# A change to a kernel

A Trainium2 kernel in raw Bass for eight cores. Each change is traced through the code before it is run; then its result is given, and at the end why.

## The inputs

From the reference program:

~~~python
kernel_name = 'mk_adaln_d1_jaxref_r4_1a2336'
~~~

The reference program's inputs, by name, type and shape, before any split over the cores:

~~~text
L0_attn_x: float32 [32, 512, 256]
L0_attn_Wq: float32 [256, 256]
L0_attn_bq: float32 [256]
L0_attn_Wk: float32 [256, 256]
L0_attn_bk: float32 [256]
L0_attn_Wv: float32 [256, 256]
L0_attn_bv: float32 [256]
L0_attn_Wq2: float32 [256, 256]
L0_attn_bq2: float32 [256]
L0_attn_Wk2: float32 [256, 256]
L0_attn_bk2: float32 [256]
L0_attn_Wv2: float32 [256, 256]
L0_attn_bv2: float32 [256]
L0_attn_Wo: float32 [256, 256]
L0_attn_bo: float32 [256]
L0_attn_gamma: float32 [256]
L0_attn_beta: float32 [256]
L0_ffn_w_gate: float32 [704, 256]
L0_ffn_w_up: float32 [704, 256]
L0_ffn_w_down: float32 [256, 704]
L0_c: float32 [32, 256]
L0_wmod: float32 [256, 1536]
~~~

## The kernel

This version passes the check below. Parts that the changes do not touch are left out, as marked.

~~~python
from contextlib import ExitStack
import concourse.bass as bass
from concourse import mybir
F32 = mybir.dt.float32
F32R = mybir.dt.float32r
ALU = mybir.AluOpType
ACT = mybir.ActivationFunctionType
AX = mybir.AxisListType
P = 128
EPS_BLOCK_LN = 1e-5
EPS_ATTN_LN = 1e-3
EPS_QK = 1e-6
# ... lines 13 to 18 left out
MIN_MAX = FP4_MAX * MIN_SCALE
ROUND_K = 2.0 ** 22 - 2.0
# ... lines 21 to 28 stand in the diff
        y_stats:0:0 y_stats:0:1 project_qk:1:0 x1_stats:0:0 project_qk:1:1 modulate:0:0 project_qk:1:2 project_qk:1:3
        modulate:0:1 x_fit:0:0 shift:1:0 shift:1:1 x1_stats:0:1 shift:1:2 x_fill:0:0 shift:1:3 x_fit:0:1 modulate:0:2
        modulate:0:3 x_fit:0:2 x_fill:0:1 stats:2:0 h_fit:0:0.- h_fill:0:0.- x_fill:0:2 y_stats:1:0 y_stats:1:1
# ... lines 32 to 39 left out
        modulate:3:1 y_stats:3:1 h_fit:2:2.- x_fit:3:1 h_fill:2:2.- x1_stats:3:1 x_fill:3:1 h_fit:2:3.- modulate:3:2
        modulate:3:3 h_fill:2:3.- residual:2:0 residual:2:1 x_fit:3:3 h_fit:3:0.- x_fill:3:3 h_fill:3:0.- h_fit:3:1.-
        residual:2:2 h_fill:3:1.- residual:2:3 h_fit:3:2.- residual:3:0 h_fill:3:2.- h_fit:3:3.0 h_fit:3:3.1
# ... lines 43 to 72 stand in the diff
        split_qk_row_low w_max:0:3 w_grid:0:1 set_gates w_scale:0:3 project_qk:0:0 w_invert:0:3 project_qk:0:1
        w_step:0:2 project_qk:0:2 sum_heads:0:1 set_rows project_qk:0:3 set_v split_rows set_bv states:0:0 sum_heads:0:3
        guard_qk:0:0 invert_qk:0:0 fold_v:0:0 fold_v_low:0:0 w_step:0:3 w_grid:0:2 attend:0:0 attend:0:1 stats:1:0
# ... lines 76 to 108 left out
        h_step:3:1.- gate_up:3:2.0 h_grid:3:1.- residual:2:3 gate_up:3:2.1 h_max:3:2.- h_scale:3:2.- h_invert:3:2.-
        turn_tail:3.1:3.3 residual:3:0 h_step:3:2.- h_grid:3:2.- gate_up:3:3.0 h_max:3:3.0 h_scale:3:3.0 h_invert:3:3.0
        gate_up:3:3.1 h_max:3:3.1 h_scale:3:3.1 h_step:3:3.0 h_invert:3:3.1 h_grid:3:3.0 residual:3:1 h_step:3:3.1
# ... lines 112 to 138 stand in the diff
    NB, L, D = x.shape
    T = L // P
    KC = D // P
    GC = gate_up_raw.shape[1] // D
    I = GC * P // 2
# ... lines 144 to 150 left out
    DTAIL = I - (DC - 1) * P
# ... lines 152 to 160 stand in the diff
        def sem(name):
# ... lines 162 to 165 left out
        sel = sb("sel", [P, NB, P], F32R)
        head_mask = sb("head_mask", [P, P])
# ... lines 168 to 174 stand in the diff
        wvT = sb("wvT", [P, KC, D])
# ... lines 176 to 178 left out
        x_in = sb("x_in", [P, T, D])
# ... lines 180 to 214 left out
        gate_s = tmp("gate_s", [NB, 2, D])
# ... lines 216 to 231 stand in the diff
        xq_m = sb("xq_m", [P, 2, XB])
# ... lines 233 to 251 left out
        hq_a = sb("hq_a", [P, I])
# ... lines 253 to 259 stand in the diff
        dn_x, dn_v, dn_a = (tmp(n, [P, NDN]) for n in ("dn_x", "dn_v", "dn_a"))
        set_up.close()
# ... lines 262 to 270 stand in the diff
        qk_bank = bank[2:4]
        qk_banks = [bank[n] for n in (2, 3, 0, 1)]
        g_bank, u_bank, q_bank, d_bank = bank[4], bank[5], bank[6], bank[7]
        LOADS = ["c", "mod_first", "qk", "vec_cols", "vec_rows", "mod_rest", "v", "wo", "gate_up_0", "gate_up_1",
                 "gate_up_2", "down"]
        loaded = {n: sem("loaded_" + n) for n in LOADS}
# ... lines 277 to 290 stand in the diff
            hq_a_ready hq_t_ready hq_g_ready hq_ready hqT_mm hqT_ready tail_h_ready dn_mm f_o_ready out_ready
            stored_0 stored_1""".split()
        S = {n: sem(n) for n in names}
        block = ctx.enter_context(nc.Block())
        def reached(eng, name, b, per, k, back=0):
            value = b * per + (k + 1 - back)
            if value > 0:
                eng.wait_ge(S[name], value)
# ... lines 299 to 324 left out
        def spread(ap):
            return ap.unsqueeze(2).broadcast_to([ap.shape[0], ap.shape[1], FP4_BLOCK])
# ... lines 327 to 344 left out
        def run(engine, steps):
            def number(word):
                if "." in word:
                    return tuple(number(part) for part in word.split("."))
                return None if word == "-" else int(word)
            for entry in ORDER[engine].split():
                name, *which = entry.split(":")
# ... lines 352 to 358 stand in the diff
            def fetch(name, dst, src):
                names = "bcd"[:len(dst.shape) - 1]
                flat = dst.rearrange(f"p {' '.join(names)} -> p ({' '.join(names)})") if len(names) > 1 else dst
                sp.dma_start(flat, src).then_inc(loaded[name], 16)
# ... lines 363 to 369 left out
            sp.dma_start(x_in[:], x_v[0]).then_inc(S["x_loaded"], 16)
# ... lines 371 to 378 left out
            def load(b):
                reached(sp, "norm1_ready", b, T, T - 1, T)
                reached(sp, "xb_ready", b, T, T - 1, T)
                sp.dma_start(x_in[:], x_v[b]).then_inc(S["x_loaded"], 16)
# ... lines 383 to 388 stand in the diff
                elif t % 2 == 1:
                    tiles = slice(t - 1, t + 1)
                else:
# ... lines 392 to 398 stand in the diff
        def _(pool):
# ... lines 400 to 404 left out
            def normaliser(b, n, ve, nm, rstd, nmr, groups, k):
# ... lines 406 to 412 left out
                pool.tensor_tensor(nmr[:, cols], nm[:, cols], rstd[:, cols], ALU.mult).then_inc(S[f"nmr{n}_ready"], 1)
# ... lines 414 to 437 left out
            def set_rows(*_):
                pool.wait_ge(loaded["vec_rows"], 16)
                pool.wait_ge(U["ga_ready"], 1)
                for n, w in enumerate((gamma, beta)):
                    pool.tensor_tensor(rows_f[:, R_G + n * D:R_G + (n + 1) * D], gates[:, 0], w,
                                       ALU.mult).then_inc(U["g_rows_ready"], 1)
            def w_fit(_, piece):
                v, w = (piece_of(a, d, piece) for a, d in ((gu_v, dn_v), (gu_x, dn_x)))
                pool.wait_ge(U["w_r_ready"], piece + 1)
                pool.tensor_tensor(blocks(v), blocks(w), spread(w_r[:, piece_blocks(piece)]),
                                   ALU.mult).then_inc(U["w_v_ready"], 1)
            def w_fill(_, piece):
                q, g = (piece_of(a, d, piece) for a, d in ((gu_a, dn_a), (gu_v, dn_v)))
                pool.wait_ge(U["w_g_ready"], piece + 1)
                pool.tensor_tensor(blocks(q), blocks(g), spread(w_s[:, piece_blocks(piece)]),
                                   ALU.mult).then_inc(U["w_q_ready"], 1)
            def y_stats(b, pair):
                cols = slice(2 * pair, 2 * pair + 2)
                reached(pool, "ve2_ready", b, 2, pair)
                reached(pool, "x1_ready", b, T, 2 * pair + 1, T)
                pool.tensor_tensor(rstd2[:, cols], ve2[:, cols], half_neg[:, cols],
                                   ALU.pow).then_inc(S["rstd2_ready"], 1)
# ... lines 460 to 483 stand in the diff
                reached(pool, "xq_t_ready", b, T, t, 2)
                reached(pool, "xq_a_ready", b, T, t, 2)
                pool.tensor_tensor(tile_blocks(xq_v[:, s]), tile_blocks(h2[:, x_tiles(b, t)]), tile_spread(xq_r[:, s]),
                                   ALU.mult).then_inc(S["xq_v_ready"], x_count(b))
            def x_fill(b, t):
# ... lines 489 to 491 left out
                pool.tensor_tensor(tile_blocks(xq[:, s]), tile_blocks(xq_g[:, s]), tile_spread(xq_ds[:, s]),
                                   ALU.mult).then_inc(S["xq_ready"], x_count(b))
            def h_fit(b, k):
# ... lines 495 to 498 left out
                pool.tensor_tensor(blocks(hq_v[:, t % 2, c]), blocks(hh[:, t % 2, c]), spread(hq_r[:, t % 2, g]),
                                   ALU.mult).then_inc(S["hq_v_ready"], 1)
# ... lines 501 to 506 left out
            def residual(b, t):
# ... lines 508 to 517 left out
        def _(act):
# ... lines 519 to 527 left out
            def stats_join(b, _):
                moments(b, 1, mv1, ve1, nm1, eps_ln[:, 0:1], 1, 0)
            def y_join(b, pair):
# ... lines 531 to 535 left out
            def x1_join(b, pair):
# ... lines 537 to 540 left out
            def set_qk(*_):
                for k in range(KC):
                    act.wait_ge(U["wqk_mm"], k + 1)
                    act.activation(wqk[0][:, k], bank[5 + k][:], ACT.Copy).then_inc(U["wqk_hi_ready"], 1)
            def set_rows(*_):
                act.wait_ge(U["mod_row_mm"], 1)
                act.activation(gate_s[:, 0], bank[4][0:NB, 0:D], ACT.Copy).then_inc(U["gate_in_ready"], 1)
                act.activation(gates[:, 0], bank[4][0:NB, 0:D], ACT.Abs, scale=2.0).then_inc(U["gate_in_ready"], 1)
                act.activation(rows_f[:, R_LN + D:R_LN + 2 * D], bank[4][0:NB, D:2 * D],
                               ACT.Copy).then_inc(U["sb_row_ready"], 1)
                act.wait_ge(U["mod_row_mm"], 2)
                act.activation(gate_s[:, 1], bank[5][0:NB, D:2 * D], ACT.Copy).then_inc(U["gate_in_ready"], 1)
                act.activation(gates[:, 1], bank[5][0:NB, D:2 * D], ACT.Abs, scale=2.0).then_inc(U["gate_in_ready"], 1)
            def set_v(*_):
                act.wait_ge(U["wvT_mm"], 1)
                act.activation(wvT[:], bank[7][:].rearrange("p (c k) -> p c k", c=KC),
# ... lines 557 to 567 stand in the diff
                act.activation(a, v, ACT.Abs, scale=ROUND_K).then_inc(U["w_a_ready"], 1)
            def w_turn(_, unit):
# ... lines 570 to 581 stand in the diff
                act.activation(xn[:, t], x_in[:, t], ACT.Identity, bias=nmr1[:, t:t + 1],
                               scale=rstd1[:, t:t + 1]).then_inc(S["norm1_ready"], 1)
            def turn_h(b, _):
# ... lines 585 to 591 left out
            def project_qk(b, t):
# ... lines 593 to 595 left out
            def spread_r(b, _):
                reached(act, "qks_r_ready", b, 1, 0)
                reached(act, "hT_mm", b, 1, 0)
                act.activation(r_sp[:].rearrange("p t (h e) -> p (t h) e", e=HEAD),
                               spread(qks_r[:].rearrange("p t h -> p (t h)")),
                               ACT.Copy).then_inc(S["r_sp_ready"], 1)
            def turn_r(b, _):
                reached(act, "o_ready", b, KC, KC - 1, KC)
                for n in range(KC):
                    reached(act, "rT_mm", b, KC, n)
                    act.activation(rT[:, n], tr_bank[n][:], ACT.Copy).then_inc(S["rT_ready"], 1)
            def fold_v(b, _):
                reached(act, "wvs_mm", b, 1, 0)
                reached(act, "o_mm", b, KC, KC - 1, KC)
                act.activation(wvs[0][:], qk_bank[1][:].rearrange("p (k e) -> p k e", k=KC),
                               ACT.Copy).then_inc(S["wvs_hi_ready"], 1)
            def modulate(b, t):
                reached(act, "nmr3_ready", b, 2, t // 2)
# ... lines 614 to 640 stand in the diff
                reached(act, "xq_g_ready", b, T, t, 2)
                act.activation(xq_a[:, s], xq_v[:, s], ACT.Abs, scale=ROUND_K).then_inc(S["xq_a_ready"], x_count(b))
            def turn_tail(hidden, x):
# ... lines 644 to 647 left out
                if hidden:
                    b, t = hidden
                    reached(act, "dn_mm", b, 2 * T, 2 * t, 4)
                    act.activation(tailH[:, t % 2], turned_[:, 0:KC], ACT.Copy).then_inc(S["tail_h_ready"], 1)
                if x:
                    b, t = x
                    reached(act, "up_mm", b, 2 * T, 2 * t + 1, 4)
                    act.activation(tailT[0][:, t % 2], turned_[:, KC:], ACT.Copy).then_inc(S["tail_hi_ready"], 1)
# ... lines 656 to 661 left out
            def h_size(b, k):
# ... lines 663 to 666 left out
            def turn_hidden(b, t):
                reached(act, "hqT_mm", b, T, t)
                reached(act, "dn_mm", b, 2 * T, 2 * t + 1, 4)
                act.activation(hqT[:, t % 2], q_bank[:].rearrange("p (k r) -> p k r", r=P),
# ... lines 671 to 678 stand in the diff
        @block.vector
        def _(dve):
# ... lines 681 to 688 left out
            def stats(b, _):
                dve.wait_ge(S["x_loaded"], (b + 1) * 16)
                reached(dve, "mv1_ready", b, T, T - 1, T)
                for t in range(T):
                    dve.bn_stats(stat1[:, t], x_in[:, t]).then_inc(S["bn1_ready"], 1)
            def stats_means(b, _):
                means(b, 1, stat1, mv1, 1, 0)
            def set_c(*_):
                dve.wait_ge(U["c_th_ready"], 1)
                dve.scalar_tensor_tensor(c_u[:], c_th[:], 1.0, c_in[:], ALU.add, ALU.mult).then_inc(U["c_u_ready"], 1)
# ... lines 699 to 730 left out
            def set_rows(*_):
# ... lines 732 to 735 left out
                dve.tensor_tensor(rows_f[:, R_YB:R_YB + D], bank[6][0:NB, 0:D], b_o, ALU.add).then_inc(U["yb_row_ready"], 1)
            def set_gates(*_):
                dve.wait_ge(U["gate_in_ready"], 4)
                dve.tensor_scalar(gate_s[:], gate_s[:], 0.0, -0.5, ALU.is_ge, ALU.add).then_inc(U["gate_sign_ready"], 1)
                dve.wait_ge(U["gate_sign_ready"], 1)
                dve.scalar_tensor_tensor(rows_f[:, R_LN + 2 * D:], gates[:, 1], 0.5, gate_s[:, 1], ALU.max,
                                         ALU.mult).then_inc(U["gb_row_ready"], 1)
                dve.scalar_tensor_tensor(gates[:, 0], gates[:, 0], 0.5, gate_s[:, 0], ALU.max,
                                         ALU.mult).then_inc(U["ga_ready"], 1)
            def set_v(*_):
                for j in range(KC):
                    dve.wait_ge(U["t_v_mm"], 1)
                    dve.tensor_scalar(t_v[:, j], bank[4][:, j * NB:(j + 1) * NB], bv[:, j:j + 1], None,
                                      ALU.add).then_inc(U["t_v_ready"], 1)
            def set_bv(*_):
                for e in range(KC):
                    dve.wait_ge(U["bvT_mm"], 1)
                    dve.tensor_scalar(bvT[:, e], bank[4][:, (KC + e) * NB:(KC + e + 1) * NB], bv2[:, e:e + 1], None,
# ... lines 754 to 760 stand in the diff
                dve.wait_ge(loaded["down" if piece == DOWN else f"gate_up_{piece}"], 16)
                dve.tensor_reduce(out=w_m[:, groups_], in_=blocks(piece_of(gu_x, dn_x, piece)), axis=AX.X, op=ALU.max,
                                  apply_absolute_value=True).then_inc(U["w_m_ready"], 1)
            def w_scale(_, piece):
                groups_ = piece_blocks(piece)
                dve.wait_ge(U["w_m_ready"], piece + 1)
                dve.tensor_scalar(w_d[:, groups_], w_m[:, groups_], *SCALE_DOWN, ALU.mult, ALU.min).then_inc(U["w_d_ready"], 1)
                dve.tensor_scalar(w_s[:, groups_], w_m[:, groups_], *SCALE, ALU.mult, ALU.min).then_inc(U["w_s_ready"], 1)
# ... lines 769 to 772 left out
            def w_step(_, piece):
                t, a, v = (piece_of(g, d, piece) for g, d in ((gu_x, dn_x), (gu_a, dn_a), (gu_v, dn_v)))
                dve.wait_ge(U["w_a_ready"], piece + 1)
                dve.scalar_tensor_tensor(t, a, ROUND_MIN, v, ALU.max, ALU.subtract).then_inc(U["w_t_ready"], 1)
# ... lines 777 to 781 left out
            def w_turn(_, unit):
# ... lines 783 to 785 left out
            def turn_h(b, _):
# ... lines 787 to 796 left out
            def project_qk(b, t):
# ... lines 798 to 810 left out
            def states(b, _):
# ... lines 812 to 817 left out
            def fold_v(b, _):
                reached(dve, "bvs_mm", b, 1, 0)
                dve.tensor_copy(bvs[:], qk_bank[0][:, KC * P:KC * P + KC]).then_inc(S["bvs_ready"], 1)
            def fold_v_low(b, _):
                reached(dve, "wvs_hi_ready", b, 1, 0)
                dve.tensor_tensor(wvs[1][:], qk_bank[1][:].rearrange("p (k e) -> p k e", k=KC),
                                  wvs[0][:].bitcast(F32), ALU.subtract).then_inc(S["wvs_lo_ready"], 1)
            def attend(b, n):
# ... lines 826 to 829 left out
                dve.scalar_tensor_tensor(oT_f[:, n], tr_bank[n][:], bvs[:, n:n + 1], rT[:, n], ALU.add,
                                         ALU.mult).then_inc(S["o_ready"], 1)
# ... lines 832 to 837 left out
                    dve.bn_stats(stat2[:, t], y[t % 2]).then_inc(S["bn2_ready"], 1)
# ... lines 839 to 850 stand in the diff
                reached(dve, "norm3_ready", b, T, tiles[1], T)
                reached(dve, "kept", b, 1, 0, 1)
                for t in tiles:
                    reached(dve, "u_ready", b, T, t)
                    reached(dve, "xb_ready", b, T, t)
                    dve.scalar_tensor_tensor(x1[:, t], y_u[:, t], rstd2[:, t:t + 1], xb[:, t], ALU.mult,
                                             ALU.add).then_inc(S["x1_ready"], 1)
            def x1_stats(b, pair):
                tiles = (2 * pair, 2 * pair + 1)
                reached(dve, "mv3_ready", b, T, tiles[1], T)
                for t in tiles:
                    reached(dve, "x1_ready", b, T, t)
                    dve.bn_stats(stat3[:, t], x1[:, t]).then_inc(S["bn3_ready"], 1)
# ... lines 864 to 914 left out
            def h_scale(b, k):
# ... lines 916 to 919 left out
                dve.tensor_scalar(hq_ds[:, t % 2, g], hq_m[:, g], MIN_MAX, SCALE_DOWN[0], ALU.max,
                                  ALU.mult).then_inc(S["hq_ds_ready"], 1)
# ... lines 922 to 926 left out
            def h_step(b, k):
# ... lines 928 to 930 left out
                dve.scalar_tensor_tensor(hq_t[:, c], hq_a[:, c], ROUND_MIN, hq_v[:, t % 2, c], ALU.max,
                                         ALU.subtract).then_inc(S["hq_t_ready"], 1)
            def h_grid(b, k):
                t, c = k[0], h_cols(k)
                h_reached(dve, "hq_t_ready", b, k)
                dve.scalar_tensor_tensor(hq_g[:, c], hq_a[:, c], ROUND_MIN, hq_t[:, c], ALU.max,
                                         ALU.subtract).then_inc(S["hq_g_ready"], 1)
            def residual(b, t):
# ... lines 939 to 945 stand in the diff
                w_turn=w_turn, stats=stats, turn_h=turn_h, project_qk=project_qk,
                sum_heads=sum_heads, invert_qk=invert_qk, states=states, fold_v=fold_v, fold_v_low=fold_v_low,
                attend=attend, y_gain=y_gain, y_add=y_add, y_stats=y_stats, x1_stats=x1_stats,
# ... lines 949 to 954 left out
        def _(pe):
# ... lines 956 to 1002 left out
            def set_v(*_):
# ... lines 1004 to 1015 left out
            def set_bv(*_):
# ... lines 1017 to 1021 left out
            def w_turn(_, unit):
                pe.wait_ge(U["w_q_ready"], min(unit, DOWN) + 1)
                if unit == 0:
                    pe.wait_ge(U["cb_row_ready"], 1)
                    pe.wait_ge(U["gate_in_ready"], 4)
                    pe.wait_ge(U["bvT_ready"], KC)
                elif unit == 1:
                    pe.wait_ge(U["yb_row_ready"], 1)
                    pe.wait_ge(U["wvT_ready"], 1)
# ... lines 1031 to 1035 left out
                for n, (dst, _) in enumerate(turned(unit)):
# ... lines 1037 to 1041 left out
                    else:
                        j = 2 * (unit - DOWN) + n
                        for k in range(KC):
                            first = k * I + min(j * P, I - P)
# ... lines 1046 to 1059 stand in the diff
                        pe.wait_ge(U["consts_ready"], 1)
                    for k in range(KC):
                        last = pe.transpose(tr_bank[k][:, t * P:(t + 1) * P], xn[:, t, k * P:(k + 1) * P], ident[:])
                last.then_inc(S["hT_mm"], 1)
            def project_qk(b, t):
# ... lines 1065 to 1080 left out
            def states(b, _):
# ... lines 1082 to 1085 left out
                last.then_inc(S["s_mm"], 1)
# ... lines 1087 to 1093 stand in the diff
                    last.then_inc(S["rT_mm"], 1)
            def fold_v(b, _):
                reached(pe, "s_ready", b, 1, 0)
                if b == 0:
                    pe.wait_ge(U["wvT_ready"], 1)
                    pe.wait_ge(U["bvT_ready"], KC)
# ... lines 1100 to 1108 left out
            def attend(b, n):
# ... lines 1110 to 1115 left out
                group(tr_bank[n][:], pairs).then_inc(S["o_mm"], 1)
            def project_o(b, t):
# ... lines 1118 to 1128 left out
                        pe.matmul(y[:, k * P:(k + 1) * P], part[:, k, tile], identr[:], start=False, stop=False,
                                  skip_group_check=True)
# ... lines 1131 to 1140 stand in the diff
                b, per, k, *back = event
# ... lines 1142 to 1176 left out
            def turn_hidden(b, t):
# ... lines 1178 to 1187 left out
            def down(b, th_):
# ... lines 1189 to 1194 left out
                for j in range(DH) if h == 0 else range(DH, DC):
                    a = hqT[:, t % 2, j] if h == 0 else tailH[:, t % 2, j - DH]
                    last = pe.matmul(d_bank[:, 0:D], a, wdn[:, j], start=j == DH, stop=j == DH - 1)
# ... lines 1198 to 1205 stand in the diff
    import numpy as np
# ... lines 1207 to 1240 left out
~~~

## The check

Each version is built for the chip and then run in the instruction-level simulator with its race detector on. The run must end, and the outputs must be finite and agree with the reference within bounds. A version can fail by a data race, a semaphore race, a deadlock, NaN or inf, wrong values, a read of memory that it has not written, or a refusal by the build. The simulator fills memory that was never written with NaN and refuses most reads of bytes that still belong to an earlier tile.

## Change 1, to the kernel above

~~~diff
--- before.py
+++ after.py
@@ -21,8 +21,8 @@
 ROUND_MIN = 2.0 ** 22 + 2.0
 ORDER = {
     "sync": """
-        shift:0:3 shift:1:3 shift:2:3 residual:0:3 residual:0:1 residual:1:3 residual:1:1 residual:2:3 residual:2:1
-        residual:3:2 residual:3:1 residual:3:3""",
+        store_rows spread:0:0 spread:1:0 spread_gb shift:0:3 shift:1:3 spread:2:0 shift:2:3 spread:3:0 residual:0:3
+        residual:0:1 residual:1:3 residual:1:1 residual:2:3 residual:2:1 residual:3:2 residual:3:1 residual:3:3""",
     "gpsimd": """
         w_fit:0:0 stats:0:0 w_fit:0:1 w_fill:0:0 w_fit:0:2 set_rows project_qk:0:0 project_qk:0:1 w_fit:0:3
         project_qk:0:2 project_qk:0:3 w_fill:0:1 shift:0:0 shift:0:1 shift:0:2 shift:0:3 stats:1:0 w_fill:0:2 w_fill:0:3
@@ -43,30 +43,30 @@
         h_fill:3:3.0 h_fill:3:3.1 residual:3:1 residual:3:2 residual:3:3""",
     "scalar": """
         set_c w_size:0:0 stats_join:0:0 norm:0:0 norm:0:1 set_qk norm:0:2 norm:0:3 w_size:0:1 turn_h:0:0 set_rows
-        project_qk:0:0 w_size:0:2 project_qk:0:1 project_qk:0:2 project_qk:0:3 split_rows set_v w_size:0:3 spread_g:0:0
-        spread_r:0:0 fold_v:0:0 turn_r:0:0 w_turn:0:0 stats_join:1:0 w_turn:0:1 spread_ln:0:0 norm:1:0 norm:1:1 norm:1:2
-        norm:1:3 turn_h:1:0 y_join:0:0 w_turn:0:2 w_turn:0:3 y_join:0:1 project_qk:1:0 project_qk:1:1 x1_join:0:0
-        modulate:0:0 project_qk:1:2 project_qk:1:3 keep:0:0 modulate:0:1 w_turn:0:4 x1_join:0:1 spread_g:1:0
-        spread_r:1:0 x_size:0:0 fold_v:1:0 turn_r:1:0 keep_late:0:0 turn_tail:-:0.0 modulate:0:2 modulate:0:3 x_size:0:1
-        gate_up:0:0.0 w_turn:0:5 gate_up:0:0.1 stats_join:2:0 x_size:0:2 spread_ln:1:0 norm:2:0 turn_tail:-:0.1 norm:2:1
-        norm:2:2 norm:2:3 h_size:0:0.- gate_up:0:1.0 turn_h:2:0 gate_up:0:1.1 y_join:1:0 y_join:1:1 turn_hidden:0:0
-        project_qk:2:0 project_qk:2:1 turn_tail:0.0:0.2 h_size:0:1.- project_qk:2:2 x1_join:1:0 project_qk:2:3
-        gate_up:0:2.0 modulate:1:0 x_size:0:3 modulate:1:1 gate_up:0:2.1 turn_hidden:0:1 spread_g:2:0 turn_tail:0.1:0.3
-        x1_join:1:1 fold_v:2:0 h_size:0:2.- spread_r:2:0 gate_up:0:3.0 modulate:1:2 x_size:1:1 turn_r:2:0 gate_up:0:3.1
-        turn_hidden:0:2 modulate:1:3 turn_tail:0.2:1.0 gate_up:1:0.0 h_size:0:3.- gate_up:1:0.1 keep:1:0 turn_hidden:0:3
-        stats_join:3:0 spread_ln:2:0 y_join:2:0 turn_tail:0.3:1.1 norm:3:0 norm:3:1 h_size:1:0.- norm:3:2 gate_up:1:1.0
-        norm:3:3 y_join:2:1 turn_h:3:0 x_size:1:3 gate_up:1:1.1 turn_hidden:1:0 project_qk:3:0 turn_tail:1.0:1.2
-        project_qk:3:1 h_size:1:1.- x1_join:2:0 project_qk:3:2 modulate:2:0 project_qk:3:3 gate_up:1:2.0 turn_hidden:1:1
-        modulate:2:1 gate_up:1:2.1 x1_join:2:1 turn_tail:1.1:1.3 spread_r:3:0 spread_g:3:0 modulate:2:2 h_size:1:2.-
-        gate_up:1:3.0 modulate:2:3 x_size:2:1 fold_v:3:0 keep_late:1:0 turn_r:3:0 gate_up:1:3.1 turn_hidden:1:2
-        turn_tail:1.2:2.0 h_size:1:3.- gate_up:2:0.0 gate_up:2:0.1 turn_hidden:1:3 keep:2:0 turn_tail:1.3:2.1 x_size:2:3
-        gate_up:2:1.0 y_join:3:0 h_size:2:0.- gate_up:2:1.1 turn_hidden:2:0 turn_tail:2.0:2.2 h_size:2:1.- x1_join:3:0
-        modulate:3:0 gate_up:2:2.0 spread_ln:3:0 gate_up:2:2.1 modulate:3:1 turn_hidden:2:1 y_join:3:1 turn_tail:2.1:2.3
-        h_size:2:2.- gate_up:2:3.0 x_size:3:1 gate_up:2:3.1 x1_join:3:1 modulate:3:2 turn_tail:2.2:3.0 keep_late:2:0
-        modulate:3:3 h_size:2:3.- gate_up:3:0.0 turn_hidden:2:2 gate_up:3:0.1 turn_tail:2.3:3.1 x_size:3:3 h_size:3:0.-
-        turn_hidden:2:3 gate_up:3:1.0 gate_up:3:1.1 keep:3:0 turn_tail:3.0:3.2 turn_hidden:3:0 h_size:3:1.-
-        gate_up:3:2.0 gate_up:3:2.1 turn_tail:3.1:3.3 h_size:3:2.- gate_up:3:3.0 turn_hidden:3:1 keep_late:3:0
-        gate_up:3:3.1 h_size:3:3.0 turn_tail:3.2:- turn_hidden:3:2 h_size:3:3.1 turn_tail:3.3:- turn_hidden:3:3""",
+        project_qk:0:0 w_size:0:2 project_qk:0:1 project_qk:0:2 project_qk:0:3 split_rows set_v w_size:0:3 spread_r:0:0
+        fold_v:0:0 turn_r:0:0 w_turn:0:0 stats_join:1:0 w_turn:0:1 norm:1:0 norm:1:1 norm:1:2 norm:1:3 turn_h:1:0
+        y_join:0:0 w_turn:0:2 w_turn:0:3 y_join:0:1 project_qk:1:0 project_qk:1:1 x1_join:0:0 modulate:0:0
+        project_qk:1:2 project_qk:1:3 keep:0:0 modulate:0:1 w_turn:0:4 x1_join:0:1 spread_r:1:0 x_size:0:0 fold_v:1:0
+        turn_r:1:0 keep_late:0:0 turn_tail:-:0.0 modulate:0:2 modulate:0:3 x_size:0:1 gate_up:0:0.0 w_turn:0:5
+        gate_up:0:0.1 stats_join:2:0 x_size:0:2 norm:2:0 turn_tail:-:0.1 norm:2:1 norm:2:2 norm:2:3 h_size:0:0.-
+        gate_up:0:1.0 turn_h:2:0 gate_up:0:1.1 y_join:1:0 y_join:1:1 turn_hidden:0:0 project_qk:2:0 project_qk:2:1
+        turn_tail:0.0:0.2 h_size:0:1.- project_qk:2:2 x1_join:1:0 project_qk:2:3 gate_up:0:2.0 modulate:1:0 x_size:0:3
+        modulate:1:1 gate_up:0:2.1 turn_hidden:0:1 turn_tail:0.1:0.3 x1_join:1:1 fold_v:2:0 h_size:0:2.- spread_r:2:0
+        gate_up:0:3.0 modulate:1:2 x_size:1:1 turn_r:2:0 gate_up:0:3.1 turn_hidden:0:2 modulate:1:3 turn_tail:0.2:1.0
+        gate_up:1:0.0 h_size:0:3.- gate_up:1:0.1 keep:1:0 turn_hidden:0:3 stats_join:3:0 y_join:2:0 turn_tail:0.3:1.1
+        norm:3:0 norm:3:1 h_size:1:0.- norm:3:2 gate_up:1:1.0 norm:3:3 y_join:2:1 turn_h:3:0 x_size:1:3 gate_up:1:1.1
+        turn_hidden:1:0 project_qk:3:0 turn_tail:1.0:1.2 project_qk:3:1 h_size:1:1.- x1_join:2:0 project_qk:3:2
+        modulate:2:0 project_qk:3:3 gate_up:1:2.0 turn_hidden:1:1 modulate:2:1 gate_up:1:2.1 x1_join:2:1
+        turn_tail:1.1:1.3 spread_r:3:0 modulate:2:2 h_size:1:2.- gate_up:1:3.0 modulate:2:3 x_size:2:1 fold_v:3:0
+        keep_late:1:0 turn_r:3:0 gate_up:1:3.1 turn_hidden:1:2 turn_tail:1.2:2.0 h_size:1:3.- gate_up:2:0.0
+        gate_up:2:0.1 turn_hidden:1:3 keep:2:0 turn_tail:1.3:2.1 x_size:2:3 gate_up:2:1.0 y_join:3:0 h_size:2:0.-
+        gate_up:2:1.1 turn_hidden:2:0 turn_tail:2.0:2.2 h_size:2:1.- x1_join:3:0 modulate:3:0 gate_up:2:2.0
+        gate_up:2:2.1 modulate:3:1 turn_hidden:2:1 y_join:3:1 turn_tail:2.1:2.3 h_size:2:2.- gate_up:2:3.0 x_size:3:1
+        gate_up:2:3.1 x1_join:3:1 modulate:3:2 turn_tail:2.2:3.0 keep_late:2:0 modulate:3:3 h_size:2:3.- gate_up:3:0.0
+        turn_hidden:2:2 gate_up:3:0.1 turn_tail:2.3:3.1 x_size:3:3 h_size:3:0.- turn_hidden:2:3 gate_up:3:1.0
+        gate_up:3:1.1 keep:3:0 turn_tail:3.0:3.2 turn_hidden:3:0 h_size:3:1.- gate_up:3:2.0 gate_up:3:2.1
+        turn_tail:3.1:3.3 h_size:3:2.- gate_up:3:3.0 turn_hidden:3:1 keep_late:3:0 gate_up:3:3.1 h_size:3:3.0
+        turn_tail:3.2:- turn_hidden:3:2 h_size:3:3.1 turn_tail:3.3:- turn_hidden:3:3""",
     "vector": """
         set_c w_max:0:0 w_scale:0:0 w_invert:0:0 w_step:0:0 stats:0:0 stats_means:0:0 w_max:0:1 set_sa w_scale:0:1
         w_invert:0:1 set_qk w_grid:0:0 w_step:0:1 turn_h:0:0 w_max:0:2 set_qk_row w_scale:0:2 split_qk_row w_invert:0:2
@@ -112,27 +112,26 @@
         h_grid:3:3.1 residual:3:2 residual:3:3""",
     "tensor": """
         set_c set_qk turn_h:0:0 set_qk_row set_rows project_qk:0:0 project_qk:0:1 project_qk:0:2 project_qk:0:3 set_v
-        states:0:0 set_bv spread_g:0:0 w_turn:0:0 fold_v:0:0 w_turn:0:1 turn_r:0:0 attend:0:0 attend:0:1 spread_ln:0:0
-        project_o:0:0 project_o:0:1 project_o:0:2 project_o:0:3 turn_h:1:0 w_turn:0:2 w_turn:0:3 project_qk:1:0
-        project_qk:1:1 project_qk:1:2 project_qk:1:3 spread_g:1:0 w_turn:0:4 states:1:0 fold_v:1:0 turn_r:1:0 w_turn:0:5
-        attend:1:0 turn_tail:-:0.0 attend:1:1 gate_up:0:0.0 project_o:1:0 gate_up:0:0.1 spread_ln:1:0 project_o:1:1
-        turn_tail:-:0.1 project_o:1:2 project_o:1:3 turn_h:2:0 gate_up:0:1.0 gate_up:0:1.1 turn_hidden:0:0
-        project_qk:2:0 turn_tail:0.0:0.2 project_qk:2:1 project_qk:2:2 project_qk:2:3 gate_up:0:2.0 spread_g:2:0
-        down:0:0.1 gate_up:0:2.1 turn_hidden:0:1 states:2:0 turn_tail:0.1:0.3 down:0:0.0 fold_v:2:0 down:0:1.1
-        down:0:1.0 gate_up:0:3.0 turn_r:2:0 gate_up:0:3.1 turn_hidden:0:2 attend:2:0 turn_tail:0.2:1.0 attend:2:1
-        gate_up:1:0.0 project_o:2:0 gate_up:1:0.1 spread_ln:2:0 project_o:2:1 turn_hidden:0:3 project_o:2:2
-        turn_tail:0.3:1.1 project_o:2:3 down:0:2.1 gate_up:1:1.0 turn_h:3:0 gate_up:1:1.1 down:0:2.0 turn_hidden:1:0
-        project_qk:3:0 project_qk:3:1 down:0:3.1 turn_tail:1.0:1.2 project_qk:3:2 project_qk:3:3 gate_up:1:2.0
-        down:0:3.0 turn_hidden:1:1 gate_up:1:2.1 turn_tail:1.1:1.3 down:1:0.1 spread_g:3:0 states:3:0 gate_up:1:3.0
+        states:0:0 set_bv w_turn:0:0 fold_v:0:0 w_turn:0:1 turn_r:0:0 attend:0:0 attend:0:1 project_o:0:0 project_o:0:1
+        project_o:0:2 project_o:0:3 turn_h:1:0 w_turn:0:2 w_turn:0:3 project_qk:1:0 project_qk:1:1 project_qk:1:2
+        project_qk:1:3 w_turn:0:4 states:1:0 fold_v:1:0 turn_r:1:0 w_turn:0:5 attend:1:0 turn_tail:-:0.0 attend:1:1
+        gate_up:0:0.0 project_o:1:0 gate_up:0:0.1 project_o:1:1 turn_tail:-:0.1 project_o:1:2 project_o:1:3 turn_h:2:0
+        gate_up:0:1.0 gate_up:0:1.1 turn_hidden:0:0 project_qk:2:0 turn_tail:0.0:0.2 project_qk:2:1 project_qk:2:2
+        project_qk:2:3 gate_up:0:2.0 down:0:0.1 gate_up:0:2.1 turn_hidden:0:1 states:2:0 turn_tail:0.1:0.3 down:0:0.0
+        fold_v:2:0 down:0:1.1 down:0:1.0 gate_up:0:3.0 turn_r:2:0 gate_up:0:3.1 turn_hidden:0:2 attend:2:0
+        turn_tail:0.2:1.0 attend:2:1 gate_up:1:0.0 project_o:2:0 gate_up:1:0.1 project_o:2:1 turn_hidden:0:3
+        project_o:2:2 turn_tail:0.3:1.1 project_o:2:3 down:0:2.1 gate_up:1:1.0 turn_h:3:0 gate_up:1:1.1 down:0:2.0
+        turn_hidden:1:0 project_qk:3:0 project_qk:3:1 down:0:3.1 turn_tail:1.0:1.2 project_qk:3:2 project_qk:3:3
+        gate_up:1:2.0 down:0:3.0 turn_hidden:1:1 gate_up:1:2.1 turn_tail:1.1:1.3 down:1:0.1 states:3:0 gate_up:1:3.0
         fold_v:3:0 down:1:0.0 turn_r:3:0 gate_up:1:3.1 down:1:1.1 attend:3:0 turn_hidden:1:2 attend:3:1
         turn_tail:1.2:2.0 down:1:1.0 gate_up:2:0.0 gate_up:2:0.1 turn_hidden:1:3 project_o:3:0 turn_tail:1.3:2.1
         down:1:2.1 project_o:3:1 gate_up:2:1.0 project_o:3:2 gate_up:2:1.1 down:1:2.0 turn_hidden:2:0 project_o:3:3
-        turn_tail:2.0:2.2 down:1:3.1 down:1:3.0 spread_ln:3:0 gate_up:2:2.0 gate_up:2:2.1 turn_hidden:2:1 down:2:0.1
-        turn_tail:2.1:2.3 down:2:0.0 gate_up:2:3.0 gate_up:2:3.1 down:2:1.1 turn_hidden:2:2 turn_tail:2.2:3.0 down:2:1.0
-        gate_up:3:0.0 gate_up:3:0.1 down:2:2.1 turn_tail:2.3:3.1 turn_hidden:2:3 down:2:2.0 gate_up:3:1.0 down:2:3.1
-        gate_up:3:1.1 down:2:3.0 turn_tail:3.0:3.2 turn_hidden:3:0 gate_up:3:2.0 gate_up:3:2.1 down:3:0.1
-        turn_tail:3.1:3.3 down:3:0.0 gate_up:3:3.0 down:3:1.1 turn_hidden:3:1 gate_up:3:3.1 turn_hidden:3:2
-        turn_tail:3.2:- down:3:1.0 down:3:2.1 down:3:2.0 turn_tail:3.3:- turn_hidden:3:3 down:3:3.1 down:3:3.0""",
+        turn_tail:2.0:2.2 down:1:3.1 down:1:3.0 gate_up:2:2.0 gate_up:2:2.1 turn_hidden:2:1 down:2:0.1 turn_tail:2.1:2.3
+        down:2:0.0 gate_up:2:3.0 gate_up:2:3.1 down:2:1.1 turn_hidden:2:2 turn_tail:2.2:3.0 down:2:1.0 gate_up:3:0.0
+        gate_up:3:0.1 down:2:2.1 turn_tail:2.3:3.1 turn_hidden:2:3 down:2:2.0 gate_up:3:1.0 down:2:3.1 gate_up:3:1.1
+        down:2:3.0 turn_tail:3.0:3.2 turn_hidden:3:0 gate_up:3:2.0 gate_up:3:2.1 down:3:0.1 turn_tail:3.1:3.3 down:3:0.0
+        gate_up:3:3.0 down:3:1.1 turn_hidden:3:1 gate_up:3:3.1 turn_hidden:3:2 turn_tail:3.2:- down:3:1.0 down:3:2.1
+        down:3:2.0 turn_tail:3.3:- turn_hidden:3:3 down:3:3.1 down:3:3.0""",
 }
 def adaln_block(nc, x, c_cols, mod_first, mod_rest, qk_pack, v_pack, wo_raw, vec_cols, vec_rows, gate_up_raw,
                 down_raw, out):
@@ -152,9 +151,11 @@
     WARM_UP = 12
     assert DC - DH == KC and L % P == 0 and D == 2 * P and 2 * I == P * GC and HALF <= 512 and NB <= 32 and T == 4
     R_QK, R_YB, R_G, R_LN, R_END = 0, 2 * D, 3 * D, 5 * D, 8 * D
+    R_PE = R_G
     LO_ROW = 64
     x_v = x.rearrange("b (p t) d -> b p t d", t=T)
     out_v = out.rearrange("b (p t) d -> b p t d", t=T)
+    spread_rows = nc.dram_tensor("spread_rows", [NB, R_END - R_G], F32, kind="Internal").ap()
     with ExitStack() as ctx:
         def sb(name, shape, dt=F32, scope=ctx):
             return scope.enter_context(nc.sbuf_tensor(name, shape, dt))
@@ -168,7 +169,9 @@
         half_neg = sb("half_neg", [P, T])
         neg_one = sb("neg_one", [P, 1])
         eps_ln = sb("eps_ln", [P, 2])
-        rows = sb("rows", [P, R_END], F32R)
+        bc = sb("bc", [P, 2, 4 * D])
+        gb_bc = sb("gb_bc", [P, NB, D])
+        rows = sb("rows", [P, R_PE], F32R)
         caT = sb("caT", [P, KC, NB])
         bvT = sb("bvT", [P, KC, NB])
         wqk = [sb(f"wqk_{n}", [P, KC, 2 * D], F32R) for n in ("hi", "lo")]
@@ -216,16 +219,13 @@
         rows_f = tmp("rows_f", [NB, R_END])
         set_up.close()
         s_f = sb("s_f", [P, KC, P])
-        g_bc = sb("g_bc", [P, 2 * D])
         xb = sb("xb", [P, T, D])
         rT = sb("rT", [P, KC, L])
         wvs = [sb(f"wvs_{n}", [P, KC, D], F32R) for n in ("hi", "lo")]
         bvs = sb("bvs", [P, KC])
         oT_f = sb("oT_f", [P, KC, L])
         y_u = sb("y_u", [P, T, D])
-        x1g = sb("x1g", [P, T * D + D])
-        x1 = x1g[:, 0:T * D].rearrange("p (t d) -> p t d", t=T)
-        ln_bc = sb("ln_bc", [P, 2 * D])
+        x1 = sb("x1", [P, T, D])
         x2n = sb("x2n", [P, 2, D])
         h2m = sb("h2m", [P, 2, D])
         h2 = sb("h2", [P, T, D])
@@ -253,7 +253,7 @@
         hq_t = sb("hq_t", [P, I])
         hq_g = hq_t
         hq = sb("hq", [P, 2, I])
-        x1k = sb("x1k", [P, T * D + D])
+        x1k = sb("x1k", [P, T, D])
         tailT = [sb("tailT_hi", [P, 2, KC, P], F32R)]
         tailH = sb("tailH", [P, 2, KC, P])
         set_up = ExitStack()
@@ -262,9 +262,8 @@
         hqT = sb("hqT", [P, 2, DH, P])
         f_o = sb("f_o", [P, 2, D])
         y_out = sb("y_out", [P, T, D])
-        x1l = sb("x1l", [P, 3 * D])
-        x1r = [x1k[:, t * D:(t + 1) * D] for t in range(2)] + [x1l[:, t * D:(t + 1) * D] for t in range(2)]
-        gb_bc = [x1k[:, T * D:]] * 2 + [x1l[:, 2 * D:]] * 2
+        x1l = sb("x1l", [P, 2, D])
+        x1r = [x1k[:, t] for t in range(2)] + [x1l[:, t] for t in range(2)]
         tailT.append(sb("tailT_lo", [P, 2, KC, P], F32R))
         bank = [ctx.enter_context(nc.psum_tensor(f"bank{n}", [P, 512], F32)) for n in range(8)]
         tr_bank = bank[0:2]
@@ -277,14 +276,14 @@
         U = {n: sem(n) for n in """warm_ready pool_step consts_ready c_th_ready c_u_ready silu_ready mod_cols_mm sa_ready ca_ready
             sa_hi_ready sa_lo_ready wqk_mm wqk_hi_ready wqk_lo_ready qk_row_mm qk_row_ready qk_row_hi_ready
             qk_row_lo_ready mod_row_mm gate_in_ready sb_row_ready cb_row_ready yb_row_ready gate_sign_ready
-            ga_ready gb_row_ready g_rows_ready rows_hi_ready rows_lo_ready wvT_mm wvT_ready t_v_mm t_v_ready
+            ga_ready gb_row_ready g_rows_ready rows_hi_ready rows_lo_ready rows_stored gb_loaded wvT_mm wvT_ready t_v_mm t_v_ready
             bvT_mm bvT_ready w_m_ready w_s_ready w_d_ready w_r_ready w_v_ready w_a_ready
             w_t_ready w_g_ready w_q_ready w_mm w_hi_ready w_lo_ready""".split()}
-        names = """x_loaded bn1_ready mv1_ready ve1_ready nm1_ready rstd1_ready nmr1_ready norm1_ready g_mm g_bc_ready
+        names = """x_loaded bn1_ready mv1_ready ve1_ready nm1_ready rstd1_ready nmr1_ready norm1_ready bc_loaded_0 bc_loaded_1
             xb_ready hT_mm hT_hi_ready hT_lo_ready qk_mm e_ready f_ready prod_ready qks_ready qks_e_ready
             qks_r_ready r_sp_ready s_mm s_ready rT_mm rT_ready wvs_mm bvs_mm wvs_hi_ready wvs_lo_ready bvs_ready
             o_mm o_ready y_mm bn2_ready mv2_ready ve2_ready rstd2_ready
-            u_ready x1_ready ln_mm gb_mm ln_bc_ready gb_ready kept kept_late bn3_ready
+            u_ready x1_ready kept kept_late bn3_ready
             mv3_ready ve3_ready nm3_ready rstd3_ready nmr3_ready norm3_ready h2m_ready h2_ready xq_m_ready
             xq_ds_ready xq_r_ready xq_v_ready xq_a_ready xq_t_ready xq_g_ready xq_ready tail_mm tail_hi_ready
             tail_lo_ready gate_mm up_mm sg_ready hh_ready hq_m_ready hq_ds_ready hq_r_ready hq_v_ready
@@ -352,7 +351,7 @@
                 b, k = map(number, which or ("0", "0"))
                 steps[name](b, k)
         def attention_set_up(eng):
-            for done, value in (("rows_lo_ready", 1), ("bvT_ready", KC), ("wvT_ready", 1)):
+            for done, value in (("rows_lo_ready", 1), ("rows_stored", 16), ("bvT_ready", KC), ("wvT_ready", 1)):
                 eng.wait_ge(U[done], value)
         @block.sync
         def _(sp):
@@ -383,6 +382,21 @@
             def load_next(b, t):
                 if t == T - 1 and (b + 1 < NB):
                     load(b + 1)
+            def store_rows(*_):
+                sp.wait_ge(U["g_rows_ready"], 2)
+                sp.wait_ge(U["cb_row_ready"], 1)
+                sp.wait_ge(U["sb_row_ready"], 1)
+                sp.wait_ge(U["gb_row_ready"], 1)
+                sp.dma_start(spread_rows, rows_f[:, R_G:]).then_inc(U["rows_stored"], 16)
+            def spread(b, _):
+                sp.wait_ge(U["rows_stored"], 16)
+                reached(sp, "u_ready", b, T, T - 1, 2 * T)
+                reached(sp, "xb_ready", b, T, T - 1, 2 * T)
+                reached(sp, "h2_ready", b, T, T - 1, 2 * T)
+                sp.dma_start(bc[:, b % 2], spread_rows[b:b + 1, 0:4 * D].broadcast_to([P, 4 * D])).then_inc(S[f"bc_loaded_{b % 2}"], 16)
+            def spread_gb(*_):
+                sp.wait_ge(U["rows_stored"], 16)
+                sp.dma_start(gb_bc[:], spread_rows[:, 4 * D:].unsqueeze(0).broadcast_to([P, NB, D])).then_inc(U["gb_loaded"], 16)
             def store(b, t):
                 if (b, t // 2) == (NB - 1, T // 2 - 1):
                     tiles = slice(t, t + 1)
@@ -392,7 +406,7 @@
                     return
                 reached(sp, "out_ready", b, T, t)
                 sp.dma_start(out_v[b][:, tiles], y_out[:, tiles]).then_inc(S[f"stored_{t // 2}"], 16)
-            run("sync", dict(shift=load_next, residual=store))
+            run("sync", dict(store_rows=store_rows, spread=spread, spread_gb=spread_gb, shift=load_next, residual=store))
             for pair in range(2):
                 sp.wait_ge(S[f"stored_{pair}"], 16 * (NB + (pair == 1)))
         @block.gpsimd
@@ -460,24 +474,22 @@
             def x1_stats(b, pair):
                 normaliser(b, 3, ve3, nm3, rstd3, nmr3, 2, pair)
             def shift(b, t):
-                if b == 0 and t == 0:
-                    attention_set_up(pool)
-                reached(pool, "g_bc_ready", b, 1, 0)
+                pool.wait_ge(S[f"bc_loaded_{b % 2}"], 16 * (b // 2 + 1))
                 reached(pool, "x1_ready", b, T, t, T)
-                pool.tensor_tensor(xb[:, t], x_in[:, t], g_bc[:, D:], ALU.add).then_inc(S["xb_ready"], 1)
+                pool.tensor_tensor(xb[:, t], x_in[:, t], bc[:, b % 2, D:2 * D], ALU.add).then_inc(S["xb_ready"], 1)
             def project_qk(b, t):
                 reached(pool, "f_ready", b, T, t)
                 reached(pool, "qks_ready", b, T, t, 2)
                 pool.tensor_tensor(qk_prod[:, t % 2], f_qk[:, t, 0:D], f_qk[:, t, D:],
                                    ALU.mult).then_inc(S["prod_ready"], 1)
             def modulate(b, t):
-                reached(pool, "ln_bc_ready", b, 1, 0)
+                pool.wait_ge(S[f"bc_loaded_{b % 2}"], 16 * (b // 2 + 1))
                 reached(pool, "norm3_ready", b, T, t)
                 reached(pool, "h2_ready", b, T, t, 2)
-                pool.tensor_tensor(h2m[:, t % 2], x2n[:, t % 2], ln_bc[:, 0:D], ALU.mult).then_inc(S["h2m_ready"], 1)
+                pool.tensor_tensor(h2m[:, t % 2], x2n[:, t % 2], bc[:, b % 2, 2 * D:3 * D], ALU.mult).then_inc(S["h2m_ready"], 1)
                 reached(pool, "h2m_ready", b, T, t)
                 reached(pool, "xq_m_ready", b, T, t, T)
-                pool.tensor_tensor(h2[:, t], h2m[:, t % 2], ln_bc[:, D:], ALU.add).then_inc(S["h2_ready"], 1)
+                pool.tensor_tensor(h2[:, t], h2m[:, t % 2], bc[:, b % 2, 3 * D:], ALU.add).then_inc(S["h2_ready"], 1)
             def x_fit(b, t):
                 s = x_slots(b, t)
                 reached(pool, "xq_r_ready", b, T, t)
@@ -557,11 +569,8 @@
                                ACT.Copy).then_inc(U["wvT_ready"], 1)
             def split_rows(*_):
                 act.wait_ge(U["yb_row_ready"], 1)
-                act.wait_ge(U["cb_row_ready"], 1)
-                act.wait_ge(U["gb_row_ready"], 1)
-                act.wait_ge(U["g_rows_ready"], 2)
                 act.wait_ge(U["consts_ready"], 1)
-                act.activation(rows[0:NB, R_YB:], rows_f[:, R_YB:], ACT.Copy).then_inc(U["rows_hi_ready"], 1)
+                act.activation(rows[0:NB, R_YB:], rows_f[:, R_YB:R_PE], ACT.Copy).then_inc(U["rows_hi_ready"], 1)
             def w_size(_, piece):
                 a, v = (piece_of(g, d, piece) for g, d in ((gu_a, dn_a), (gu_v, dn_v)))
                 act.wait_ge(U["w_v_ready"], piece + 1)
@@ -570,12 +579,6 @@
                 act.wait_ge(U["w_mm"], unit + 1)
                 for src, parts in turned(unit):
                     act.activation(parts[0], src, ACT.Copy).then_inc(U["w_hi_ready"], 1)
-            def spread_g(b, _):
-                if b == 0:
-                    attention_set_up(act)
-                reached(act, "g_mm", b, 1, 0)
-                reached(act, "x1_ready", b, T, T - 1, T)
-                act.activation(g_bc[:], tr_bank[0][:], ACT.Copy).then_inc(S["g_bc_ready"], 1)
             def norm(b, t):
                 reached(act, "nmr1_ready", b, 1, 0)
                 reached(act, "rT_mm", b, KC, KC - 1, KC)
@@ -614,27 +617,19 @@
                 reached(act, "h2m_ready", b, T, t, 2)
                 act.activation(x2n[:, t % 2], x1[:, t], ACT.Identity, bias=nmr3[:, t:t + 1],
                                scale=rstd3[:, t:t + 1]).then_inc(S["norm3_ready"], 1)
-            def spread_ln(b, _):
-                reached(act, "ln_mm", b, 1, 0)
-                reached(act, "h2_ready", b, T, T - 1, T)
-                act.activation(ln_bc[:], tr_bank[0][:], ACT.Copy).then_inc(S["ln_bc_ready"], 1)
-                reached(act, "gb_mm", b, 1, 0)
-                reached(act, "kept", b, 1, 0, 1)
-                act.activation(x1g[:, T * D:], tr_bank[1][:, 0:D], ACT.Copy).then_inc(S["gb_ready"], 1)
             def keep(b, _):
                 if b == 0:
                     act.wait_ge(U["w_mm"], DOWN)
                 reached(act, "x1_ready", b, T, T - 1)
-                reached(act, "gb_ready", b, 1, 0)
                 reached(act, "out_ready", b, T, 1, T)
                 reached(act, "kept_late", b, 1, 0, 1)
-                act.activation(x1k[:], x1g[:], ACT.Copy).then_inc(S["kept"], 1)
+                act.activation(x1k[:], x1[:], ACT.Copy).then_inc(S["kept"], 1)
             def keep_late(b, _):
                 if b == 0:
                     act.wait_ge(U["w_mm"], UNITS)
                 reached(act, "kept", b, 1, 0)
                 reached(act, "out_ready", b, T, T - 1, T)
-                act.activation(x1l[:], x1k[:, 2 * D:], ACT.Copy).then_inc(S["kept_late"], 1)
+                act.activation(x1l[:], x1k[:, 2:], ACT.Copy).then_inc(S["kept_late"], 1)
             def x_size(b, t):
                 s = x_slots(b, t)
                 reached(act, "xq_v_ready", b, T, t)
@@ -671,8 +666,8 @@
                                ACT.Copy).then_inc(S["hqT_ready"], 1)
             run("scalar", dict(
                 set_c=set_c, set_qk=set_qk, set_rows=set_rows, set_v=set_v, split_rows=split_rows,
-                w_size=w_size, w_turn=w_turn, spread_g=spread_g, norm=norm, turn_h=turn_h, project_qk=project_qk,
-                spread_r=spread_r, turn_r=turn_r, fold_v=fold_v, spread_ln=spread_ln, keep=keep,
+                w_size=w_size, w_turn=w_turn, norm=norm, turn_h=turn_h, project_qk=project_qk,
+                spread_r=spread_r, turn_r=turn_r, fold_v=fold_v, keep=keep,
                 keep_late=keep_late, modulate=modulate, x_size=x_size, turn_tail=turn_tail,
                 gate_up=gate_up, h_size=h_size, turn_hidden=turn_hidden, stats_join=stats_join, y_join=y_join,
                 x1_join=x1_join))
@@ -754,7 +749,7 @@
                                       ALU.add).then_inc(U["bvT_ready"], 1)
             def split_rows(*_):
                 dve.wait_ge(U["rows_hi_ready"], 1)
-                dve.tensor_tensor(rows[LO_ROW:LO_ROW + NB, R_YB:], rows_f[:, R_YB:], rows[0:NB, R_YB:].bitcast(F32),
+                dve.tensor_tensor(rows[LO_ROW:LO_ROW + NB, R_YB:], rows_f[:, R_YB:R_PE], rows[0:NB, R_YB:].bitcast(F32),
                                   ALU.subtract).then_inc(U["rows_lo_ready"], 1)
             def w_max(_, piece):
                 groups_ = piece_blocks(piece)
@@ -839,12 +834,12 @@
             def y_means(b, pair):
                 means(b, 2, stat2, mv2, 2, pair)
             def y_gain(b, pair):
-                reached(dve, "g_bc_ready", b, 1, 0)
+                dve.wait_ge(S[f"bc_loaded_{b % 2}"], 16 * (b // 2 + 1))
                 for t in (2 * pair, 2 * pair + 1):
                     reached(dve, "mv2_ready", b, T, t)
                     reached(dve, "x1_ready", b, T, t, T)
                     dve.scalar_tensor_tensor(y_u[:, t], qk_bank[pair][:, t % 2 * D:(t % 2 + 1) * D], mv2[:, t, 0:1],
-                                             g_bc[:, 0:D], ALU.subtract, ALU.mult).then_inc(S["u_ready"], 1)
+                                             bc[:, b % 2, 0:D], ALU.subtract, ALU.mult).then_inc(S["u_ready"], 1)
             def y_add(b, pair):
                 tiles = (2 * pair, 2 * pair + 1)
                 reached(dve, "rstd2_ready", b, 2, pair)
@@ -939,7 +934,9 @@
                 reached(dve, "dn_mm", b, 2 * T, 2 * t + 1)
                 reached(dve, "kept" if t < 2 else "kept_late", b, 1, 0)
                 reached(dve, "out_ready", b, T, t, 2)
-                dve.tensor_tensor(f_o[:, t % 2], d_bank[:, 0:D], gb_bc[t], ALU.mult).then_inc(S["f_o_ready"], 1)
+                if b == 0 and t == 0:
+                    dve.wait_ge(U["gb_loaded"], 16)
+                dve.tensor_tensor(f_o[:, t % 2], d_bank[:, 0:D], gb_bc[:, b], ALU.mult).then_inc(S["f_o_ready"], 1)
             run("vector", dict(
                 set_c=set_c, set_qk=set_qk, set_qk_row=set_qk_row, set_rows=set_rows, set_gates=set_gates,
                 set_v=set_v, set_bv=set_bv, split_rows=split_rows, w_scale=w_scale, w_step=w_step, w_grid=w_grid,
@@ -1046,14 +1043,8 @@
                             last = pe.transpose(d_bank[:, (j % 2 * KC + k) * P:(j % 2 * KC + k + 1) * P],
                                                 dn_a[:, first:first + P], ident[:])
                 last.then_inc(U["w_mm"], 1)
-            def spread_g(b, _):
-                reached(pe, "f_ready", b, T, 2)
-                if b == 0:
-                    pe.wait_ge(U["rows_lo_ready"], 1)
-                pe.matmul(tr_bank[0][:], sel[:, b], rows[:, R_G:R_G + 2 * D], start=True, stop=True).then_inc(S["g_mm"], 1)
             def turn_h(b, _):
-                reached(pe, "ln_bc_ready", b, 1, 0, 1)
-                reached(pe, "gb_ready", b, 1, 0, 1)
+                reached(pe, "o_ready", b, KC, KC - 1, KC)
                 for t in range(T):
                     reached(pe, "norm1_ready", b, T, t)
                     if b == 0 and t == 0:
@@ -1087,7 +1078,6 @@
             def turn_r(b, _):
                 reached(pe, "r_sp_ready", b, 1, 0)
                 reached(pe, "f_ready", b, T, T - 1)
-                reached(pe, "g_bc_ready", b, 1, 0)
                 for n in range(KC):
                     for t in range(T):
                         last = pe.transpose(tr_bank[n][:, t * P:(t + 1) * P], r_sp[:, t, n * P:(n + 1) * P], ident[:])
@@ -1131,10 +1121,6 @@
                 for n in range(KC):
                     last = pe.matmul(y, oT_f[:, n, tile], wo[:, n], start=False, stop=n == KC - 1)
                 last.then_inc(S["y_mm"], 1)
-            def spread_ln(b, _):
-                reached(pe, "o_ready", b, KC, KC - 1)
-                pe.matmul(tr_bank[0][:], sel[:, b], rows[:, R_LN:R_LN + 2 * D], start=True, stop=True).then_inc(S["ln_mm"], 1)
-                pe.matmul(tr_bank[1][:, 0:D], sel[:, b], rows[:, R_LN + 2 * D:], start=True, stop=True).then_inc(S["gb_mm"], 1)
             def turn_tail(hidden, x):
                 turned_, late = tail_bank(x), tail_bank(x) is not q_bank
                 event = tail_event(hidden, x)
@@ -1198,8 +1184,8 @@
                 last.then_inc(S["dn_mm"], 1)
             run("tensor", dict(
                 set_c=set_c, set_qk=set_qk, set_qk_row=set_qk_row, set_rows=set_rows, set_v=set_v, set_bv=set_bv,
-                w_turn=w_turn, spread_g=spread_g, turn_h=turn_h, project_qk=project_qk, states=states, turn_r=turn_r,
-                fold_v=fold_v, attend=attend, project_o=project_o, spread_ln=spread_ln, turn_tail=turn_tail,
+                w_turn=w_turn, turn_h=turn_h, project_qk=project_qk, states=states, turn_r=turn_r,
+                fold_v=fold_v, attend=attend, project_o=project_o, turn_tail=turn_tail,
                 gate_up=gate_up, turn_hidden=turn_hidden, down=down))
 NCORES = 8
 def kernel(**inputs):
~~~

### Trace

1. Hunks in order.
- ORDER: "sync" gains `store_rows`, four `spread`, `spread_gb`. "scalar" and "tensor" lose `spread_g` and `spread_ln`.
- Constants: `R_PE = R_G` = 3D, and a DRAM scratch `spread_rows` [NB, 5D].
- SBUF: adds `bc` [P,2,4D] and `gb_bc` [P,NB,D]. `rows` shrinks from 8D to 3D. `g_bc`, `ln_bc` and the tails of `x1g`, `x1k`, `x1l` go.
- Semaphores: six names leave S and `bc_loaded_0/1` enter. U gains `rows_stored`, `gb_loaded`. `attention_set_up` gains `rows_stored`.
- SP: new DMA steps.
- Pool: `shift` and `modulate` read `bc`, and `shift` loses `attention_set_up(pool)`.
- ScalarE: `split_rows` is narrower, `spread_g`/`spread_ln` go, and `keep` copies x1 only.
- VectorE: `split_rows`, `y_gain` and `residual` change operands.
- TensorE: two steps go, `turn_h` waits `o_ready`, and `turn_r` loses `g_bc_ready`.

2. Row layout. `R_YB, R_G, R_LN, R_END` = 2D, 3D, 5D, 8D. `store_rows` sends `rows_f[:, R_G:]`, 5D wide, matching the DRAM shape. Columns 0:2D are the two `g_rows`, 2D:4D the old `ln_bc` pair, and 4D:5D the `gb` row. `y_gain` uses 0:D, `shift` D:2D, `modulate` 2D:3D then 3D:, and `gb_bc` 4D:. These equal the old `g_bc`, `ln_bc` and `gb` slices. TensorE still needs only QK and YB, columns 0:3D, and `split_rows` writes `rows[..., R_YB:]`, D wide, from `rows_f[:, R_YB:R_PE]`, D wide. Values agree.

3. Are the rows complete when stored? SP waits `g_rows_ready` 2 (two increments in pool `set_rows`), `cb_row_ready` 1, `sb_row_ready` 1, `gb_row_ready` 1. Those cover all five D-wide pieces. The readers of DRAM wait `rows_stored` 16; the Trainium skill says only the full 16 means the data landed, and that the same queue is not a substitute for that wait. The DRAM read-after-write closes there.

4. DMA legality. `spread_rows[b:b+1, 0:4D].broadcast_to([P, 4D])` matches `bc[:, b % 2]`, and the [P,NB,D] broadcast matches `gb_bc[:]`. Types are F32 on both sides, only the source repeats, and SBUF takes partitions from dim 0. The helper `spread(ap)` keeps its meaning elsewhere, since the new `spread` is local to the sync function. Legal as printed.

5. Slot reuse of `bc`. b=2 writes slot 0. `reached(sp, "u_ready", 2, 4, 3, 8)` is 8+4-8 = 4, and likewise `xb_ready` 4 and `h2_ready` 4. These are the last readers of batch 0. b=3 waits 8 of each. b=0 and 1 wait nothing, and their slots are untouched. Consumers wait 16 for b=0,1 and 32 for b=2,3 on a semaphore per slot. The second DMA on a semaphore is issued only after the first batch's waits have passed, so no increment can meet a wrong wait.

6. Does SP order deadlock? The prefix is `store_rows spread:0:0 spread:1:0 spread_gb shift:0:3`. All row producers depend on loads issued before `run`, not on later SP entries. `shift:1:3` waits `xb_ready` 8; `spread:2:0` waits `h2_ready` 4; `shift:2:3` waits `xb_ready` 12, fed by `spread:2:0`; `spread:3:0` waits `h2_ready` 8. Only then does `residual:0:3` store. Could `modulate:1:3` need that store? Batch 1's pool `residual` would be what needs it, so `modulate:1:3` must precede `residual:1:0` on Pool. Those entries are left out. In the printed tail `modulate:3:3` stands before `residual:2:0`, and ScalarE has `modulate:1:3` before `gate_up:1:0.0`, which `residual:1:0` needs. No printed cycle.

7. `x_in` read by `shift`. The old `g_bc_ready` followed batch b's projection and so implied the load; `bc_loaded` for b=1 can arrive early. Is the read still ordered? Pool runs `project_qk:1:3`, which waits `f_ready` 8, before `shift:1:0`; batch 0 has `project_qk:0:3` before `shift:0:0`. `f_ready` follows norm and load. For b=2 and 3 the Pool order is left out. Closed for the printed batches.

8. PSUM `tr_bank`. `turn_h` b waits `o_ready` b*2+2-2 = 2b, so `attend` of b-1 has been read out. The removed `spread_ln` was the only user between. In `turn_r`, `f_ready` T-1 covers `hT` and `qk_banks` 2 and 3, because projection consumes the turned copies and f follows. `g_bc_ready` guarded a reader that no longer exists. The lines of `tail_event` are left out, and nothing printed names a removed semaphore.

9. `attention_set_up` lost from ScalarE. Its first writes over the set-up area are `wvs` in `fold_v` (after `wvs_mm`) and `rT` (after `rT_mm`). TensorE `fold_v` waits `s_ready`, `wvT_ready`, `bvT_ready`, and `turn_r` follows it on that queue. VectorE `split_rows` and `set_bv` stand before `states`. `rows_stored` before `s_ready` would come from `attention_set_up` inside `states`, whose lines are left out.

10. Lost from Pool: `shift:0:0` writes `xb`, over closed set-up bytes. `bc_loaded_0` implies `rows_stored`, hence the producers of the stored rows. It does not imply `rows_lo_ready`, `bvT_ready` or `wvT_ready`. Does `xb` lie on bytes that those still read? After `s_f` (KC*P*4 = 1024 B), `xb` takes bytes 1024 to 5120 of the set-up area. `rows_f` is declared last of the temporaries, far in if the earlier ones hold weight packs. Which temporary holds 1024 to 5120 is left out. If it is the first modulation weights or the QK pack, their use ends before `f_ready` 4, which Pool has seen at `project_qk:0:3`. If it is the V pack or `t_v`, a race is open. Undecided, leaning safe.

11. Residual path. `gb_bc[:, b]` is never rewritten, and its first read waits `gb_loaded` 16. `keep` copies [P,T,D] to [P,T,D], and `keep_late` copies `x1k[:, 2:]`, [P,2,D]. `x1r` indexes match, and `kept`/`kept_late` waits stay.

12. Space with D=256, NB=4: +8192 +4096, -5120 (`rows`), -2048, -2048, and -1024 three times: net 0 at the end. Midway the `dn` temporaries sit 1024 B higher; the total cannot be formed. Semaphores fall by two overall.

13. Weighing: values, DMA ordering and slot counts close. The riskiest new access is `xb` in `shift:0:0`, guarded only by `pool.wait_ge(S[f"bc_loaded_{b % 2}"], ...)` together with the earlier `f_ready` wait. A data race there is the leading failure, with a hidden Pool-order deadlock behind it. The forecast is a pass, with moderate confidence.

Verdict before the run: it passes the check (chance of passing: 63 in 100).

### Result

The version passed the check.

## Why change 1 passed

A near version failed with a semaphore race:

~~~text
SemaphoreRace: Pool (I-187) waits for semaphore $169 bc_loaded >= 16, which can be met by SP (I-71) (incremented it to 16) and also by SP (I-73) (incremented it to 32): on hardware the wait may pass after either.
~~~

From that version to this one:

~~~diff
--- before.py
+++ after.py
@@ -280,5 +280,5 @@
             bvT_mm bvT_ready w_m_ready w_s_ready w_d_ready w_r_ready w_v_ready w_a_ready
             w_t_ready w_g_ready w_q_ready w_mm w_hi_ready w_lo_ready""".split()}
-        names = """x_loaded bn1_ready mv1_ready ve1_ready nm1_ready rstd1_ready nmr1_ready norm1_ready bc_loaded
+        names = """x_loaded bn1_ready mv1_ready ve1_ready nm1_ready rstd1_ready nmr1_ready norm1_ready bc_loaded_0 bc_loaded_1
             xb_ready hT_mm hT_hi_ready hT_lo_ready qk_mm e_ready f_ready prod_ready qks_ready qks_e_ready
             qks_r_ready r_sp_ready s_mm s_ready rT_mm rT_ready wvs_mm bvs_mm wvs_hi_ready wvs_lo_ready bvs_ready
@@ -394,5 +394,5 @@
                 reached(sp, "xb_ready", b, T, T - 1, 2 * T)
                 reached(sp, "h2_ready", b, T, T - 1, 2 * T)
-                sp.dma_start(bc[:, b % 2], spread_rows[b:b + 1, 0:4 * D].broadcast_to([P, 4 * D])).then_inc(S["bc_loaded"], 16)
+                sp.dma_start(bc[:, b % 2], spread_rows[b:b + 1, 0:4 * D].broadcast_to([P, 4 * D])).then_inc(S[f"bc_loaded_{b % 2}"], 16)
             def spread_gb(*_):
                 sp.wait_ge(U["rows_stored"], 16)
@@ -475,5 +475,5 @@
                 normaliser(b, 3, ve3, nm3, rstd3, nmr3, 2, pair)
             def shift(b, t):
-                pool.wait_ge(S["bc_loaded"], 16 * (b + 1))
+                pool.wait_ge(S[f"bc_loaded_{b % 2}"], 16 * (b // 2 + 1))
                 reached(pool, "x1_ready", b, T, t, T)
                 pool.tensor_tensor(xb[:, t], x_in[:, t], bc[:, b % 2, D:2 * D], ALU.add).then_inc(S["xb_ready"], 1)
@@ -484,5 +484,5 @@
                                    ALU.mult).then_inc(S["prod_ready"], 1)
             def modulate(b, t):
-                pool.wait_ge(S["bc_loaded"], 16 * (b + 1))
+                pool.wait_ge(S[f"bc_loaded_{b % 2}"], 16 * (b // 2 + 1))
                 reached(pool, "norm3_ready", b, T, t)
                 reached(pool, "h2_ready", b, T, t, 2)
@@ -835,5 +835,5 @@
                 means(b, 2, stat2, mv2, 2, pair)
             def y_gain(b, pair):
-                dve.wait_ge(S["bc_loaded"], 16 * (b + 1))
+                dve.wait_ge(S[f"bc_loaded_{b % 2}"], 16 * (b // 2 + 1))
                 for t in (2 * pair, 2 * pair + 1):
                     reached(dve, "mv2_ready", b, T, t)
~~~

The new row path holds because each broadcast into `bc[:, b % 2]` raises the semaphore of its own slot, `.then_inc(S[f"bc_loaded_{b % 2}"], 16)`. Readers wait `16 * (b // 2 + 1)`: 16 for b = 0 and 1, 32 for b = 2 and 3.

SP issues `spread:0:0` and `spread:1:0` back to back, with no wait for a reader between them. With the near version's single `bc_loaded`, both DMAs could be in flight on one count. Its message says so: Pool's wait for 16 can be met by SP (I-71), which brings it to 16, and by SP (I-73), which brings it to 32. Only `spread` raises `bc_loaded`, and its first two issues bring it to 16 and to 32, so I-71 and I-73 are these two broadcasts. The DMA page gives the chip's form of the rule: with two DMAs in flight on one semaphore, early engine completions of the later one can fill the count, so each in-flight slot needs its own.

Within one slot the next increment is held back. `spread:2:0` waits for `u_ready`, `xb_ready` and `h2_ready` at 4, which batch 0's consumers reach only after their wait of 16; `spread:3:0` waits for 8. These waits also protect the bytes of the slot. The DRAM scratch is protected by `sp.wait_ge(U["rows_stored"], 16)` after `store_rows` has waited for the row producers.

The trace in hindsight. The forecast was right. Step 5 decided it, with one semaphore per slot and reuse waits of 4 and 8, although it did not name the shared-semaphore danger that the near version met.

The sum in step 12 holds: `x1`, `x1k` and `x1l` lose D floats, 1024 bytes, each, and +12288 - 5120 - 2048 - 2048 - 3072 = 0. 

Steps 6, 7, 9 and 10 rested on left-out lines; step 10 leaned safe on a guess about which temporary held `xb`'s bytes. The pass settles the deadlock doubt of step 6 and, for the simulator's detector, the ordering doubts of 7, 9 and 10.

To carry over. When rows are broadcast by DMA into alternating buffers, check whether two loads can be in flight on one semaphore; give each slot its own, and check that its next load waits for the consumers of the previous one.
